# A change to a kernel

A Trainium2 kernel in raw Bass. Each change is traced through the code before it is run; then its result is given, and at the end why.

## The inputs

From the reference program:

~~~python
kernel_name = 'mk_flamingo_gated_d1_seqx_r4_a6f72b'
~~~

The reference program's inputs, by name, type and shape:

~~~text
x: float32 [4, 512, 512]
ctx_512: float32 [4, 512, 128]
g_xattn: float32 [1]
g_ffn: float32 [1]
L0_xattn_W_k: float32 [128, 128]
L0_xattn_b_k: float32 [128]
L0_xattn_ln_gamma: float32 [512]
L0_xattn_ln_beta: float32 [512]
L0_ffn_gate_weight: float32 [8, 512]
L0_ffn_w_gate: float32 [8, 352, 512]
L0_ffn_w_up: float32 [8, 352, 512]
L0_ffn_w_down: float32 [8, 512, 352]
L0_ffn_sw_gate: float32 [704, 512]
L0_ffn_sw_up: float32 [704, 512]
L0_ffn_sw_down: float32 [512, 704]
~~~

## The kernel

This version passes the check below. Parts that the changes do not touch are left out, as marked.

~~~python
import concourse.bass as bass
from concourse import mybir
from contextlib import ExitStack
B, I, H = 4, 512, 512
DC = 128
E, F, TOPK = 8, 352, 2
FS = 2 * F
P = 128
T = B * I
NTILE = T // P
NPAIR = NTILE // 2
HC = H // P
FC = -(-F // P)
FP = FC * P
GATE, UP, DOWN = 0, HC * F, 2 * HC * F
UNIT = DOWN + FC * H
EIGHTHS = 8
CHUNK = UNIT // EIGHTHS
EXPERT_CHUNKS = E * EIGHTHS
STAGES = 4
STEP_CHUNKS = (4, 7, 7, 7, 8, 8, 8, 15)
STEP_FIRST = tuple(sum(STEP_CHUNKS[:m]) for m in range(NPAIR))
PAIR = 2 * P
Q, L = 4, P // 4
THIRDS = 3
FULL = FS // P
HALF = FS - FULL * P
BLOCK = 2 * HC * PAIR
LAST_GATE = 2 * BLOCK
LAST_MIX = LAST_GATE + HC * P
LAST_UP = LAST_MIX + HC * P
SDOWN = LAST_UP + HC * P
SHARED = SDOWN + (FULL + 1) * H
SHARED_CHUNKS = 8
SCHUNK = SHARED // SHARED_CHUNKS
SHARED_UNITS = NPAIR * THIRDS
SLOT_TILES = (T * TOPK + E * (P - 1)) // P
TABLE = SLOT_TILES + 1
TAIL = 32
ROW = TAIL + 2 * H
SPAN = T + P
SLOT_ROWS = E * SPAN + P
LN_EPS, SIM_EPS = 1e-5, 1e-6
WSCALE = 256.0
def flamingo_block(nc, x, xT, ctxT, wkT, bk, gates, gamma, beta, gwT, ssrc, wsrc, out):
    fp32, fp16 = mybir.dt.float32, mybir.dt.float16
    i32, u32 = mybir.dt.int32, mybir.dt.uint32
    ALU, ACT, AX = mybir.AluOpType, mybir.ActivationFunctionType, mybir.AxisListType
    ds = bass.ds
    x1_d = nc.dram_tensor("x1_d", (T, H), fp32, kind="Internal").ap()
    slots_d = nc.dram_tensor("slots_d", (SLOT_ROWS, ROW // 2), fp32, kind="Internal").ap()
    def by_tile(ap):
        return ap[0:T, :].rearrange("(n p) d -> n p d", p=P)
# ... lines 54 to 56 left out
    with ctx:
        def sb(name, shape, dt):
            return ctx.enter_context(nc.sbuf_tensor(name, shape, dt))
        def pb(name, shape, dt):
            return ctx.enter_context(nc.psum_tensor(name, shape, dt))
        def sem(name):
            return ctx.enter_context(nc.semaphore(name))
        ws = sb("ws", [P, 2, SHARED], fp16)
        wr = sb("wr", [P, E, 2, UNIT], fp16)
        def overlay(expert, offset, words, dt=fp32):
            flat = wr[:, :, :, :].rearrange("p e s n -> p (e s n)")
            at = expert * 2 * UNIT + 2 * offset
            v = flat[:, at:at + 2 * words]
            return v if dt == fp16 else v.bitcast(dt)
# ... lines 71 to 80 left out
        def slot_rows(m, dt=fp16):
            per = ROW if dt == fp16 else ROW // 2
            return overlay(4 + 3 * (m // 4), m % 4 * ROW, ROW, dt).rearrange("p (t n) -> p t n", t=2, n=per)
        def halves(m, t):
            return slot_rows(m)[:, t, TAIL:ROW].rearrange("p (q s i) -> p q s i", q=Q, s=2)
# ... lines 86 to 88 left out
        slots_t = sb("slots_t", [P, 2, 2, HC, P], fp16)
# ... lines 90 to 96 left out
        rows = sb("rows", [P, 2, H], fp32)
        grouped = ring[:, 0, :, :, :, :].rearrange("p t s c n -> p t (s c n)")
        def by_quadrant(rows_ap):
            return rows_ap.rearrange("p (q i) -> p q i", q=Q)
# ... lines 101 to 137 left out
        before = sb("before", [P, 2 * NPAIR + 1, E], fp16)
# ... lines 139 to 143 left out
        first_slot = sb("first_slot", [P, 2, E], fp32)
        ranks = sb("ranks", [P, 2, E], fp32)
        chosen_rank = sb("chosen_rank", [P, 2, 2, E], fp32)
        slot_f = sb("slot_f", [P, 2, 2], fp32)
        slot_of = sb("slot_of", [P, NPAIR, 2, 2], i32)
        squares_out = slots_flat[:, 3 * P:3 * P + I].bitcast(mybir.dt.bfloat16)
        token_ids = sb("token_ids", [P, 2], i32)
        masked_exp = sb("masked_exp", [P, 2, TAIL // 2 - 1], fp32)
        meta = sb("meta", [P, 2, TAIL // 2], fp32)
        tile_count = sb("tile_count", [1, 2, E], i32)
        ends = sb("ends", [1, 4, E], fp32)
        iota_s = sb("iota_s", [1, TABLE], fp32)
        tab = slots_t[0:1, 0, 1, :, :].rearrange("p c n -> p (c n)").bitcast(fp32)[:, 0:3 * TABLE]\
            .rearrange("p (k s) -> p k s", k=3)
        tile_expert = sb("tile_expert", [1, TABLE], i32)
        tile_row = sb("tile_row", [1, TABLE], i32)
        shift = sb("shift", [1, 2, E + 1], fp32)
        misc = pb("misc", [P, 512], fp32)
        sim_ps = pb("sim_ps", [P, 2, 512], fp32)
        g_ps = pb("g_ps", [P, 512], fp32)
        u_ps = pb("u_ps", [P, 512], fp32)
        d_ps = pb("d_ps", [P, 2, 512], fp32)
        xt_ps = pb("xt_ps", [P, 2, HC, P], fp16)
        ht_v = sim_ps[:, 1, :].bitcast(fp16)[:, 0:2 * FP].rearrange("p (s c n) -> p s c n", s=2, c=FC)
        logits_ps = misc[:, 0:2 * E]
        ranks_ps = misc[:, 32:32 + 2 * E]
        totals_ps = misc[:, 64:64 + E]
        gate_ps = [g_ps[:, :], xt_ps[:, :, :, :].rearrange("p s c n -> p (s c n)").bitcast(fp32)]
        turn_ps = [d_ps[:, t, :].bitcast(fp16).rearrange("p (s c n) -> p s c n", s=2, c=HC) for t in range(2)]
        first_turn_ps = [xt_ps[:, :, :, :], turn_ps[1]]
        prep_ps = [misc[:, :], g_ps[:, :], u_ps[:, :], d_ps[:, 0, :]]
        past = sim_ps[0:1, 0, 0:TABLE * E].rearrange("p (s e) -> p s e", e=E)
        past_end = sim_ps[0:1, 1, 0:TABLE * E].rearrange("p (s e) -> p s e", e=E)
        wk_loaded, bk_loaded, gates_loaded = sem("wk_loaded"), sem("bk_loaded"), sem("gates_loaded")
        gamma_beta_loaded, router_loaded = sem("gamma_beta_loaded"), sem("router_loaded")
        ctx_loaded = [sem(f"ctx_loaded{b}") for b in range(B)]
        xt_loaded = [sem(f"xt_loaded{b}") for b in range(B)]
        shared_loaded = [sem(f"shared_loaded{i}") for i in range(SHARED_CHUNKS // 2)]
        x_loaded = [sem(f"x_loaded{r}") for r in range(2)]
        eighth_loaded = [sem(f"eighth_loaded{r}") for r in range(STAGES)]
        x1_stored = [sem(f"x1_stored{t}") for t in range(2)]
        x1_loaded = [sem(f"x1_loaded{t}") for t in range(2)]
        tokens_turned, tokens_in_psum = sem("tokens_turned"), sem("tokens_in_psum")
        out_stored = [sem(f"out_stored{t}") for t in range(2)]
        cleared, rows_added = sem("cleared"), sem("rows_added")
        slots_scattered = [sem(f"slots_scattered{g}") for g in range(2)]
        meta_loaded = [sem(f"meta_loaded{r}") for r in range(2)]
        slots_regrouped = [sem(f"slots_regrouped{r}") for r in range(2)]
        kv_ready, kv_transposed, xkv_ready = sem("kv_ready"), sem("kv_transposed"), sem("xkv_ready")
        first_xkv_ready, sims_ready = sem("first_xkv_ready"), sem("sims_ready")
        logits_ready, ranks_ready = sem("logits_ready"), sem("ranks_ready")
        gate_ready, up_ready, down_ready = sem("gate_ready"), sem("up_ready"), sem("down_ready")
        hidden_transposed = sem("hidden_transposed")
        kv_biased, kv_keys_out, xkv_out, columns_out = (
            sem("kv_biased"), sem("kv_keys_out"), sem("xkv_out"), sem("columns_out"))
        gates_tanh, tanh_ready, sims_exp, router_exp = (
            sem("gates_tanh"), sem("tanh_ready"), sem("sims_exp"), sem("router_exp"))
        tokens_normed, tokens_high, hidden_high = sem("tokens_normed"), sem("tokens_high"), sem("hidden_high")
        eighth_high, shared_high_made, sims_squared = sem("eighth_high"), sem("shared_high_made"), sem("sims_squared")
        vector_order, router_split = sem("vector_order"), sem("router_split")
        shared_low_made, kv_centred = sem("shared_low_made"), sem("kv_centred")
        sims_var_ready, sims_left, max_ready = sem("sims_var_ready"), sem("sims_left"), sem("max_ready")
        x1_ready, x1_var_ready, shift_ready = sem("x1_ready"), sem("x1_var_ready"), sem("shift_ready")
        gate_left, hidden_ready, hidden_left, tokens_left = (
            sem("gate_left"), sem("hidden_ready"), sem("hidden_left"), sem("tokens_left"))
        half_low, pad_cleared = sem("half_low"), sem("pad_cleared")
        rows_ready, logits_left, ranks_left = sem("rows_ready"), sem("logits_left"), sem("ranks_left")
        router_max_ready, counts_ready = sem("router_max_ready"), sem("counts_ready")
        slots_ready, tables_ready = sem("slots_ready"), sem("tables_ready")
        pool_order, constants_made = sem("pool_order"), sem("constants_made")
        sims_root, x1_root, hidden_low, tokens_low = sem("sims_root"), sem("x1_root"), sem("hidden_low"), sem("tokens_low")
        eighth_low = sem("eighth_low")
        dve_held, pool_held, sp_held = sem("dve_held"), sem("pool_held"), sem("sp_held")
        block = ctx.enter_context(nc.Block())
        def slot_steps(eng, step):
            for s in range(3):
                step(s, s % 2)
            with eng.Fori(1, SLOT_TILES // 2) as k:
                step(2 * k + 1, 1)
                step(2 * k + 2, 0)
            step(SLOT_TILES, 1)
        @block.sync
        def _(sp):
            def load(to, what, signal):
                sp.dma_start(to, what).then_inc(signal, 16)
# ... lines 229 to 248 left out
            def load_eighth(i):
                if i >= STAGES:
                    sp.wait_ge(eighth_low, i - STAGES + 1)
                sp.dma_start(stage[:, i % STAGES, :], wsrc[i]).then_inc(eighth_loaded[i % STAGES], 16)
            def store_x1(n):
                for t in range(2):
                    sp.wait_ge(x1_ready, 2 * n + t + 1)
                    sp.dma_start(x1_tiles[2 * n + t], x1_buf[:, t, :]).then_inc(x1_stored[t], 16)
            def load_x1(m, t):
                if m:
                    sp.wait_ge(out_stored[t], 16 * m)
                sp.wait_ge(x1_stored[t], 16 * (m + 1))
                sp.dma_start(rows[:, t, :], x1_tiles[2 * m + t]).then_inc(x1_loaded[t], 16)
            def store_out(m, t):
                sp.wait_ge(rows_ready, 2 * m + t + 1)
                sp.dma_start(out_tiles[2 * m + t], rows[:, t, :]).then_inc(out_stored[t], 16)
            def load_x(n):
                sp.wait_ge(tokens_low, 2 * n - 2)
                sp.dma_start(x_in[:, n % 2, :, :], x_pairs[n]).then_inc(x_loaded[n % 2], 16)
            def write_pads(e):
                sp.dma_start(slots_d[e * SPAN:e * SPAN + P, :], pad_row.bitcast(fp32)).then_inc(cleared, 16)
            def step(m):
                n, c = m + 1, STEP_CHUNKS[m]
                i = STEP_FIRST[m] + STAGES
                if m:
                    load_x1(m - 1, 0)
                    load_x1(m - 1, 1)
                store_x1(n)
                for u in range(c - 4):
                    load_eighth(i + u)
                if m:
                    store_out(m - 1, 0)
                if n + 2 < NPAIR:
                    load_x(n + 2)
                load_eighth(i + c - 4)
                if m:
                    store_out(m - 1, 1)
                load_eighth(i + c - 3)
                load_eighth(i + c - 2)
                if m == NPAIR - 2:
                    load_x1(m, 0)
                    load_x1(m, 1)
                load_eighth(i + c - 1)
                if 1 <= m <= 3:
                    for e in range(3 * m - 3, 3 * m):
                        write_pads(e)
            def load_meta(s, r):
                if not (isinstance(s, int) and s < 2):
                    sp.wait_ge(rows_added, 16 * (s - 1))
                row = sp.value_load(tile_row[0:1, ds(s, 1)], min_val=0, max_val=SLOT_ROWS - P)
                sp.dma_start(meta[:, r, :], slots_d[ds(row, P), 0:TAIL // 2]).then_inc(meta_loaded[r], 16)
            def regroup(s, r):
                if not (isinstance(s, int) and s < 2):
                    sp.wait_ge(tokens_left, s - 1)
                row = sp.value_load(tile_row[0:1, ds(s, 1)], min_val=0, max_val=SLOT_ROWS - P)
                for q in range(Q):
                    at = TAIL // 2 + q * H // Q
                    sp.dma_start(grouped[q * L:(q + 1) * L, r, :].bitcast(fp32).rearrange("j (b f) -> j b f", b=Q),
                                 slots_d[ds(row, P), at:at + H // Q].rearrange("(b j) f -> j b f", b=Q))\
                      .then_inc(slots_regrouped[r], 16)
            store_x1(0)
# ... lines 310 to 312 left out
            sp.wait_ge(constants_made, 10)
            sp.dma_start(out[T:T + P, :], pad_row[:, TAIL:ROW].bitcast(fp32)).then_inc(cleared, 16)
            for m in range(NPAIR - 1):
                step(m)
# ... lines 317 to 327 left out
            load_x1(NPAIR - 1, 1)
            sp.wait_ge(tables_ready, 1)
            sp.wait_ge(cleared, 16 * (E + 2))
            sp.wait_ge(slots_scattered[0], 64 * 4)
            sp.wait_ge(slots_scattered[1], 64 * 4)
# ... lines 333 to 343 left out
            regroup(4, 0)
            with sp.Fori(1, SLOT_TILES // 2 - 1) as k:
                load_meta(2 * k, 0)
                regroup(2 * k + 3, 1)
                load_meta(2 * k + 1, 1)
                regroup(2 * k + 4, 0)
            load_meta(SLOT_TILES - 3, 0)
            regroup(SLOT_TILES, 1)
            load_meta(SLOT_TILES - 2, 1)
            load_meta(SLOT_TILES - 1, 0)
            sp.wait_ge(out_stored[0], 16 * NPAIR)
            sp.wait_ge(out_stored[1], 16 * NPAIR)
            sp.wait_ge(rows_added, 16 * SLOT_TILES)
        @block.gpsimd
        def _(pool):
            pool.memset(id32, 0.0).then_inc(pool_order, 1)
            pool.memset(id16[:, :], 0.0).then_inc(pool_order, 1)
            pool.memset(ones[:, :], 1.0).then_inc(pool_order, 1)
            pool.memset(pad_row, 0.0).then_inc(pool_order, 1)
            pool.memset(masked_exp[:, :, :], 0.0).then_inc(pool_order, 1)
            pool.wait_ge(pool_order, 5)
            for m in (id32, id16[:, :]):
                pool.affine_select(out=m, in_=m, compare_op=ALU.not_equal, fill=1.0, base=0,
                                   pattern=[[-1, P]], channel_multiplier=1).then_inc(constants_made, 1)
            pool.affine_select(out=below[:, :], in_=ones[:, :], compare_op=ALU.is_gt, fill=0.0, base=0,
# ... lines 369 to 372 left out
            pool.iota(token_ids[:, :], [[P, 2]], base=0, channel_multiplier=1).then_inc(constants_made, 1)
            pool.iota(pad_row[:, 0:2].bitcast(i32), [[1, 1]], base=T, channel_multiplier=1).then_inc(constants_made, 1)
            pool.iota(tile_expert[:, :], [[1, TABLE]], base=0, channel_multiplier=0).then_inc(constants_made, 1)
            pool.memset(shift[:, 0, E:E + 1], float(E * SPAN)).then_inc(constants_made, 1)
            pool.wait_ge(constants_made, 10)
            def third_low_half(m, k):
                U = THIRDS * m + k
                pool.wait_ge(hidden_high, U + 1)
                if k < 2:
                    pool.tensor_tensor(hid_t[:, FULL + 2 * k:FULL + 2 * k + 2, :].rearrange("p c n -> p (c n)"),
                                       act_h[:, U % 2, :],
                                       hid_t[:, 2 * k:2 * k + 2, :].rearrange("p c n -> p (c n)"),
                                       ALU.subtract).then_inc(hidden_low, 1)
                else:
                    pool.tensor_tensor(hid_t[:, 2 * FULL - 1, :], act_h[:, U % 2, 0:PAIR], hid_t[:, FULL - 1, :],
                                       ALU.subtract).then_inc(hidden_low, 1)
            def hidden_low_half(U, p):
                pool.wait_ge(hidden_high, U + 1)
                pool.tensor_tensor(act_hl[:, p, 1, 0:F], act_h[:, p, 0:F], act_hl[:, p, 0, 0:F], ALU.subtract)\
                    .then_inc(hidden_low, 1)
            def root_sims(n):
                pool.wait_ge(sims_var_ready, n + 1)
                pool.tensor_tensor(sims_r[:, :], sims_q[:, :], half_m[:, :], ALU.pow).then_inc(sims_root, 1)
            def root_x1(n):
                pool.wait_ge(x1_var_ready, n + 1)
                pool.tensor_tensor(x1_r[:, :], x1_q[:, :], half_m[:, :], ALU.pow).then_inc(x1_root, 1)
            def tokens_low_half(n):
                for t in range(2):
                    pool.wait_ge(tokens_high, 2 * n + t + 1)
                    pool.tensor_tensor(halves(n, t)[:, :, 1, :], by_quadrant(x_in[:, n % 2, t, :]), halves(n, t)[:, :, 0, :],
                                       ALU.subtract).then_inc(tokens_low, 1)
            def scatter(m, t):
                pool.wait_ge(slots_ready, m + 1)
                pool.wait_ge(tokens_low, 2 * m + 2)
                for c in range(2):
                    pool.indirect_dma_start(
                        out=slots_d, out_offset=bass.IndirectOffsetOnAxis(slot_of[:, m, c, t:t + 1], 0),
                        in_=slot_rows(m, fp32)[:, t, :], in_offset=None).then_inc(slots_scattered[m // 4], 16)
            def step(m):
                n = m + 1
                if m:
                    third_low_half(m - 1, 2)
                root_x1(n)
                tokens_low_half(n)
                if m:
                    scatter(m - 1, 0)
                if n < NPAIR - 1:
                    root_sims(n + 1)
                third_low_half(m, 0)
                if m:
                    scatter(m - 1, 1)
                third_low_half(m, 1)
            root_sims(0)
            root_x1(0)
            root_sims(1)
            for m in range(NPAIR - 1):
                step(m)
            third_low_half(NPAIR - 2, 2)
            scatter(NPAIR - 2, 0)
            scatter(NPAIR - 2, 1)
            scatter(NPAIR - 1, 0)
            third_low_half(NPAIR - 1, 0)
            scatter(NPAIR - 1, 1)
            third_low_half(NPAIR - 1, 1)
            third_low_half(NPAIR - 1, 2)
            def slot_step(s, r):
                if not (isinstance(s, int) and s == SLOT_TILES):
                    hidden_low_half(SHARED_UNITS + s, r)
                if not (isinstance(s, int) and s == 0):
                    pool.wait_ge(rows_ready, NTILE + s)
                    if isinstance(s, int) and s == 1:
                        pool.wait_ge(out_stored[0], 16 * NPAIR)
                        pool.wait_ge(out_stored[1], 16 * NPAIR)
                    else:
                        pool.wait_ge(rows_added, 16 * (s - 1))
                    pool.sem_inc(pool_held, 1)
                    pool.indirect_dma_start(
                        out=out, out_offset=bass.IndirectOffsetOnAxis(meta[:, 1 - r, 0:1].bitcast(i32), 0),
                        in_=rows[:, 1 - r, :], in_offset=None, compute_op=ALU.add).then_inc(rows_added, 16)
            slot_steps(pool, slot_step)
        @block.scalar
        def _(act):
            def prep_kv(b):
                if b == 0:
                    act.wait_ge(bk_loaded, 16)
                act.wait_ge(kv_ready, b + 1)
                act.activation(kv_t[:, b, :], prep_ps[b], ACT.Identity, bias=bk_sb[:, 0:1],
                               accum_out=ksum[:, b:b + 1]).then_inc(kv_biased, 1)
            def prep_keys(b):
                act.wait_ge(kv_transposed, b + 1)
                if b >= 2:
                    act.wait_ge(xkv_ready, b - 1)
                act.activation(kv_keys[b % 2].rearrange("p c d -> p (c d)"), prep_ps[b], ACT.Copy)\
                   .then_inc(kv_keys_out, 1)
            def prep_xkv(b):
                act.wait_ge(xkv_ready, b + 1)
                cols = slice(2 * P, I) if b == 0 else slice(0, I)
                act.activation(xkv_t[:, b, cols], prep_ps[b][:, cols], ACT.Copy).then_inc(xkv_out, 1)
            def square_sims(n):
                for t in range(2):
                    act.wait_ge(sims_ready, 2 * n + t + 1)
                    if n:
                        act.wait_ge(sims_var_ready, n)
                    act.wait_ge(sims_squared, 2 * n + t)
                    act.activation(squares_out, sim_ps[:, t, :], ACT.Square, accum_out=sims_squares[:, t:t + 1])\
                       .then_inc(sims_squared, 1)
            def exp_sims(n):
                act.wait_ge(max_ready, n + 1)
                for t in range(2):
                    act.activation(x1_buf[:, t, :], x1_buf[:, t, :], ACT.Exp, bias=neg_max[:, t:t + 1],
                                   accum_out=esum[:, t:t + 1]).then_inc(sims_exp, 1)
            def exp_router(m):
                act.wait_ge(router_max_ready, m + 1)
                for t in range(2):
                    act.activation(router_e[:, t, :], logits[:, t, :], ACT.Exp, bias=neg_top[:, t:t + 1], scale=1.0 / WSCALE,
                                   accum_out=router_sum[:, t:t + 1]).then_inc(router_exp, 1)
# ... lines 489 to 499 left out
            def tokens_out(n, t):
                act.wait_ge(tokens_in_psum, 2 * n + t + 1)
                if n > 1:
                    act.wait_ge(up_ready, THIRDS * (n - 1))
                    act.wait_ge(logits_ready, n - 1)
                act.activation(ring[:, n % 2, t, :, :, :], turn_ps[t] if n else first_turn_ps[t], ACT.Copy).then_inc(tokens_turned, 1)
            def shared_high(c):
                act.wait_ge(shared_loaded[c // 2], 16)
                act.activation(ws[:, 0, c * SCHUNK:(c + 1) * SCHUNK], stage_s[:, c, :], ACT.Copy, scale=WSCALE)\
                   .then_inc(shared_high_made, 1)
# ... lines 510 to 527 left out
            def third_tanh(m, k):
                U = THIRDS * m + k
                act.wait_ge(gate_ready, U + 1)
                if U > 1:
                    act.wait_ge(hidden_low, U - 1)
                    if k == 1:
                        act.wait_ge(half_low, m)
                act.activation(act_h[:, U % 2, :], gate_ps[U % 2], ACT.Tanh, scale=0.5 / WSCALE).then_inc(tanh_ready, 1)
            def third_high(m, k):
                U = THIRDS * m + k
# ... lines 538 to 546 left out
            def mlp_act(U, p):
                act.wait_ge(gate_ready, U + 1)
                act.wait_ge(hidden_low, U - 1)
                if isinstance(U, int) and U == SHARED_UNITS + 1:
                    act.wait_ge(half_low, NPAIR)
                act.activation(act_h[:, p, 0:F], g_ps[:, 0:F], ACT.Tanh, scale=0.5 / WSCALE).then_inc(tanh_ready, 1)
                act.wait_ge(hidden_ready, U + 1)
                act.activation(act_hl[:, p, 0, 0:F], act_h[:, p, 0:F], ACT.Copy).then_inc(hidden_high, 1)
            def step(m):
                n, i, c = m + 1, STEP_FIRST[m], STEP_CHUNKS[m]
                split_eighth(i)
                third_tanh(m, 0)
                if m == 0:
                    prep_keys(3)
                for u in range(1, c - 4):
                    split_eighth(i + u)
                norm(n)
                if m == 0:
                    prep_xkv(3)
                if n + 1 < NPAIR:
                    square_sims(n + 1)
                third_high(m, 0)
                split_eighth(i + max(c - 4, 1))
                third_tanh(m, 1)
                for u in range(max(c - 3, 2), c - 1):
                    split_eighth(i + u)
                tokens_out(n, 0)
                third_high(m, 1)
                third_tanh(m, 2)
                tokens_out(n, 1)
                if n + 1 < NPAIR:
                    exp_sims(n + 1)
                exp_router(m)
                third_high(m, 2)
                split_eighth(i + c - 1)
# ... lines 582 to 631 left out
            def slot_step(s, r):
                if not (isinstance(s, int) and s == SLOT_TILES):
                    mlp_act(SHARED_UNITS + s, r)
            slot_steps(act, slot_step)
        @block.vector
        def _(dve):
            chain = {"n": 0}
            def tick(ins):
                chain["n"] += 1
                ins.then_inc(vector_order, 1)
            def settle():
                dve.wait_ge(vector_order, chain["n"])
# ... lines 644 to 648 left out
            def center(b):
                dve.wait_ge(kv_biased, b + 1)
                tick(dve.tensor_scalar(kmean[:, b:b + 1], ksum[:, b:b + 1], -1.0 / I, None, ALU.mult))
                settle()
                dve.tensor_scalar(kv_t[:, b, :], kv_t[:, b, :], kmean[:, b:b + 1], None, ALU.add).then_inc(kv_centred, 1)
            def router_weights():
                dve.wait_ge(router_loaded, 16)
                tick(dve.tensor_scalar(router_hl[:, 0, :, :], router_w[:, :, :], WSCALE, None, ALU.mult))
                settle()
                dve.scalar_tensor_tensor(router_hl[:, 1, :, :].rearrange("p c e -> p (c e)"),
                                         router_w[:, :, :].rearrange("p c e -> p (c e)"), WSCALE,
                                         router_hl[:, 0, :, :].rearrange("p c e -> p (c e)"),
                                         ALU.mult, ALU.subtract).then_inc(router_split, 1)
            def shared_low(c):
                dve.wait_ge(shared_high_made, c + 1)
                at, to = c * SCHUNK, (c + 1) * SCHUNK
                if c < SHARED_CHUNKS - 1:
                    dve.scalar_tensor_tensor(ws[:, 1, at:to], stage_s[:, c, :], WSCALE, ws[:, 0, at:to],
                                             ALU.mult, ALU.subtract).then_inc(shared_low_made, 1)
                else:
                    last = SHARED - H
                    dve.scalar_tensor_tensor(ws[:, 1, at:last], stage_s[:, c, 0:last - at], WSCALE, ws[:, 0, at:last],
                                             ALU.mult, ALU.subtract).then_inc(shared_low_made, 1)
                    dve.scalar_tensor_tensor(ws[0:HALF, 1, last:to], stage_s[0:HALF, c, last - at:SCHUNK], WSCALE,
                                             ws[0:HALF, 0, last:to], ALU.mult, ALU.subtract).then_inc(shared_low_made, 1)
            def weight_low(i):
                dve.wait_ge(eighth_high, i + 1)
                w = wr[:, i // EIGHTHS, :, (i % EIGHTHS) * CHUNK:(i % EIGHTHS + 1) * CHUNK]
                dve.scalar_tensor_tensor(w[:, 1, :], stage[:, i % STAGES, :], WSCALE, w[:, 0, :],
                                         ALU.mult, ALU.subtract).then_inc(eighth_low, 1)
            def third_gate(m, k):
                U = THIRDS * m + k
                dve.wait_ge(tanh_ready, U + 1)
                if k < 2:
                    dve.scalar_tensor_tensor(act_h[:, U % 2, :], act_h[:, U % 2, :], 1.0, gate_ps[U % 2],
                                             ALU.add, ALU.mult).then_inc(gate_left, 1)
                else:
                    half = act_h[0:HALF, U % 2, PAIR:2 * PAIR]
# ... lines 687 to 692 left out
            def third_hidden(m, k):
                U = THIRDS * m + k
                dve.wait_ge(gate_left, U + 1)
                dve.wait_ge(up_ready, U + 1)
                if k < 2:
                    dve.scalar_tensor_tensor(act_h[:, U % 2, :], act_h[:, U % 2, :], 0.5 / WSCALE ** 2, u_ps[:, :],
                                             ALU.mult, ALU.mult).then_inc(hidden_ready, 1)
                else:
                    dve.scalar_tensor_tensor(act_h[:, U % 2, 0:PAIR], act_h[:, U % 2, 0:PAIR], 0.5 / WSCALE ** 2,
                                             u_ps[:, 0:PAIR], ALU.mult, ALU.mult).then_inc(hidden_ready, 1)
            def half_low_half(m):
                U = THIRDS * m + 2
                dve.wait_ge(hidden_high, U + 1)
                dve.tensor_tensor(hid_t[HALF:P, 2 * FULL, :], act_h[0:HALF, U % 2, PAIR:2 * PAIR],
                                  hid_t[0:HALF, 2 * FULL, :], ALU.subtract).then_inc(half_low, 1)
            def mlp_hidden(U, p):
                dve.wait_ge(tanh_ready, U + 1)
                dve.scalar_tensor_tensor(act_h[:, p, 0:F], act_h[:, p, 0:F], 1.0, g_ps[:, 0:F], ALU.add, ALU.mult)\
                   .then_inc(gate_left, 1)
                dve.wait_ge(gate_left, U + 1)
                dve.wait_ge(up_ready, U + 1)
                dve.scalar_tensor_tensor(act_h[:, p, 0:F], act_h[:, p, 0:F], 0.5 / WSCALE ** 2, u_ps[:, 0:F],
                                         ALU.mult, ALU.mult).then_inc(hidden_ready, 1)
            def hidden_out(s, p):
                dve.wait_ge(hidden_transposed, s + 1)
                dve.tensor_copy(act_t[:, p, :, :, :], ht_v).then_inc(hidden_left, 1)
            def shared_out(m, t):
                dve.wait_ge(down_ready, 2 * m + t + 1)
                dve.wait_ge(x1_loaded[t], 16 * (m + 1))
                dve.scalar_tensor_tensor(rows[:, t, :], d_ps[:, t, :], ffn_gate[:, 0:1], rows[:, t, :], ALU.mult, ALU.add)\
                   .then_inc(rows_ready, 1)
            def attention_x_stats(n):
                dve.wait_ge(x_loaded[n % 2], 16 * (n // 2 + 1))
                for t in range(2):
                    tick(dve.bn_stats(stats_x[:, t, :], x_in[:, n % 2, t, :]))
            def attention_scale(n):
                settle()
                for t in range(2):
                    tick(dve.bn_aggr(moments_x[:, t, :], stats_x[:, t, :]))
                settle()
                tick(dve.tensor_scalar(x_term[:, :], moments_x[:, :, 1], LN_EPS, SIM_EPS * H, ALU.add, ALU.mult))
                settle()
                dve.wait_ge(sims_squared, 2 * n + 2)
                dve.scalar_tensor_tensor(sims_q[:, :], sims_squares[:, :], 1.0 / I, x_term[:, :], ALU.mult, ALU.add)\
                   .then_inc(sims_var_ready, 1)
# ... lines 738 to 747 left out
            def attention_top(n):
                for t in range(2):
                    dve.wait_ge(sims_left, 2 * n + t + 1)
                    tick(dve.tensor_tensor_reduce(out=x1_buf[:, t, :], in0=x1_buf[:, t, :], in1=beta_b, scale=1.0,
                                                  scalar=-3.0e38, op0=ALU.add, op1=ALU.max,
                                                  accum_out=sims_max[:, t:t + 1]))
                settle()
                dve.tensor_scalar(neg_max[:, :], sims_max[:, :], -1.0, None, ALU.mult).then_inc(max_ready, 1)
            def attention_add(n):
                dve.wait_ge(sims_exp, 2 * n + 2)
                tick(dve.reciprocal(rsum[:, :], esum[:, :]))
                settle()
                tick(dve.tensor_scalar(coef[:, :], rsum[:, :], gates_t[:, 0:1], None, ALU.mult))
                settle()
                for t in range(2):
                    dve.scalar_tensor_tensor(x1_buf[:, t, :], x1_buf[:, t, :], coef[:, t:t + 1], x_in[:, n % 2, t, :],
                                             ALU.mult, ALU.add).then_inc(x1_ready, 1)
            def attention_var(n):
                for t in range(2):
                    dve.wait_ge(x1_ready, 2 * n + t + 1)
                    tick(dve.bn_stats(stats_x1[:, t, :], x1_buf[:, t, :]))
                settle()
                for t in range(2):
                    tick(dve.bn_aggr(moments_x1[:, t, :], stats_x1[:, t, :]))
                settle()
                dve.tensor_scalar(x1_q[:, :], moments_x1[:, :, 1], LN_EPS, None, ALU.add).then_inc(x1_var_ready, 1)
            def attention_norm(n):
                dve.wait_ge(x1_root, n + 1)
                dve.scalar_tensor_tensor(x1_shift[:, :], moments_x1[:, :, 0], -1.0, x1_r[:, :], ALU.mult, ALU.mult)\
                   .then_inc(shift_ready, 1)
            def first_tokens_low(t):
                dve.wait_ge(tokens_high, t + 1)
                dve.tensor_tensor(halves(0, t)[:, :, 1, :], by_quadrant(x_in[:, 0, t, :]), halves(0, t)[:, :, 0, :],
                                  ALU.subtract).then_inc(tokens_low, 1)
            def route_choose(m):
                dve.wait_ge(logits_ready, m + 1)
# ... lines 784 to 788 left out
                for t in range(2):
                    tick(dve.max_index(top8_at[:, t, :], top8[:, t, :], logits[:, t, :]))
                dve.tensor_scalar(neg_top[:, :], top8[:, :, 0], -1.0 / WSCALE, None, ALU.mult).then_inc(router_max_ready, 1)
                settle()
                tick(dve.tensor_copy(choice[:, :, :], top8_at[:, :, 0:2]))
# ... lines 794 to 801 left out
                settle()
                dve.tensor_tensor(before[:, 2 * m + 2, :], before[:, 2 * m + 1, :], both[:, 1, :], ALU.add).then_inc(counts_ready, 1)
            def route_place(m):
                dve.wait_ge(ranks_ready, m + 1)
                dve.tensor_tensor(ranks[:, :, :].rearrange("p t e -> p (t e)"), ranks_ps,
                                  first_slot[:, :, :].rearrange("p t e -> p (t e)"), ALU.add).then_inc(ranks_left, 1)
                dve.wait_ge(router_exp, 2 * m + 2)
                tick(dve.tensor_tensor(masked_exp[:, :, 0:E], router_e[:, :, :], both[:, :, :], ALU.mult))
# ... lines 810 to 823 left out
                dve.tensor_tensor(slot_rows(m, fp32)[:, :, 1:TAIL // 2], masked_exp[:, :, :],
                                  probs_rsum[:, :].unsqueeze(2).broadcast_to((P, 2, TAIL // 2 - 1)), ALU.mult).then_inc(slots_ready, 1)
            def slot_tables():
                tick(dve.tensor_scalar(tile_count[:, 0, :], totals_ps[0:1, :], float(P - 1), None, ALU.add))
# ... lines 828 to 844 left out
                tick(dve.tensor_tensor(shift[:, 1, 0:E], shift[:, 0, 1:E + 1], shift[:, 0, 0:E], ALU.subtract))
                tick(dve.tensor_reduce(tab[:, 0, :], past, AX.X, ALU.add))
                settle()
                tick(dve.tensor_tensor(past_end, past, shift[:, 1:2, 0:E].broadcast_to((1, TABLE, E)), ALU.mult))
                tick(dve.tensor_scalar(tile_expert[:, :], tab[:, 0, :], float(E - 1), None, ALU.min))
                settle()
                tick(dve.tensor_reduce(tab[:, 1, :], past_end, AX.X, ALU.add))
                settle()
                tick(dve.scalar_tensor_tensor(tab[:, 2, :], iota_s[:, :], float(P), tab[:, 1, :], ALU.mult, ALU.add))
                settle()
                dve.tensor_scalar(tile_row[:, :], tab[:, 2, :], shift[:, 0, 0:1], float(E * SPAN), ALU.add, ALU.min)\
                   .then_inc(tables_ready, 1)
            def step(m):
                n, q, i, c = m + 1, m + 2, STEP_FIRST[m], STEP_CHUNKS[m]
                attention_add(n)
                third_gate(m, 0)
                if m:
                    half_low_half(m - 1)
                weight_low(i)
                if m == 0:
                    shared_low(4)
                attention_var(n)
                third_hidden(m, 0)
                attention_norm(n)
                if m == 0:
                    shared_low(5)
                for u in range(1, c - 4):
                    weight_low(i + u)
                if q < NPAIR:
                    attention_x_stats(q)
                if m:
                    route_place(m - 1)
                    shared_out(m - 1, 0)
                if q < NPAIR:
                    attention_scale(q)
                weight_low(i + max(c - 4, 1))
                if m:
                    shared_out(m - 1, 1)
                third_gate(m, 1)
                if q < NPAIR:
                    attention_logits(q)
                third_hidden(m, 1)
                route_choose(m)
                for u in range(max(c - 3, 2), c - 2):
                    weight_low(i + u)
                if q < NPAIR:
                    attention_top(q)
                if m == 0:
                    shared_low(6)
                if m == NPAIR - 2:
                    route_place(m)
                third_gate(m, 2)
                weight_low(i + c - 2)
                third_hidden(m, 2)
                if m == 0:
                    shared_low(7)
                weight_low(i + c - 1)
# ... lines 902 to 928 left out
            def slot_tokens_out(s, r):
                if not (isinstance(s, int) and s == 0):
                    dve.wait_ge(up_ready, SHARED_UNITS - 1 + s)
                dve.wait_ge(slots_regrouped[r], 64 * (s // 2 + 1) if isinstance(s, int) else 32 * (s - r) + 64)
                dve.transpose(slots_t[:, r, :, :, :].rearrange("p s c (b j) -> p b (s c) j", b=Q),
                              grouped[:, r, :].rearrange("p (b k j) -> p b k j", b=Q, j=L)).then_inc(tokens_left, 1)
# ... lines 935 to 948 left out
            weight_low(i + 6)
            weight_low(i + 7)
            third_gate(m, 1)
            weight_low(i + 8)
            third_hidden(m, 1)
            slot_tables()
            third_gate(m, 2)
            third_hidden(m, 2)
            weight_low(i + 9)
            half_low_half(m)
            weight_low(i + 10)
            weight_low(i + 11)
            slot_tokens_out(0, 0)
            weight_low(i + 12)
            weight_low(i + 13)
            shared_out(m, 0)
            weight_low(i + 14)
            dve.wait_ge(eighth_low, EXPERT_CHUNKS)
            dve.memset(act_hl[:, :, :, F:FP], 0.0).then_inc(pad_cleared, 1)
            def slot_step(s, r):
                U = SHARED_UNITS + s
                if not (isinstance(s, int) and s == 0):
                    hidden_out(s - 1, 1 - r)
                if not (isinstance(s, int) and s == SLOT_TILES):
                    slot_tokens_out(s + 1, 1 - r)
                    mlp_hidden(U, r)
                if isinstance(s, int) and s == 0:
                    return
                e = dve.value_load(tile_expert[0:1, ds(s - 1, 1)], min_val=0, max_val=E - 1)
                dve.wait_ge(meta_loaded[1 - r], 16 * ((s - 1) // 2 + 1) if isinstance(s, int) else 8 * (s + r))
                dve.sem_inc(dve_held, 1)
                dve.wait_ge(down_ready, NTILE + s)
                if isinstance(s, int) and s < 3:
                    dve.wait_ge(out_stored[s - 1], 16 * NPAIR)
                else:
                    dve.sem_inc(dve_held, 1)
                    dve.wait_ge(rows_added, 16 * (s - 2))
                    dve.sem_inc(dve_held, 1)
                w = meta[:, 1 - r, ds(e + 1, 1)]
                dve.tensor_scalar(rows[:, 1 - r, :], d_ps[:, 1 - r, :], w, ffn_gate[:, 0:1], ALU.mult, ALU.mult)\
                   .then_inc(rows_ready, 1)
            shared_out(m, 1)
            dve.wait_ge(tables_ready, 1)
            slot_steps(dve, slot_step)
        @block.tensor
        def _(pe):
            PRODUCTS = ((0, 0), (0, 1), (1, 0))
            UP_FIRST = 1
            def prep_kv(b):
                pe.wait_ge(ctx_loaded[b], 16)
                pe.matmul(prep_ps[b], wk_sb, ctx_t[:, b, :], start=True, stop=True).then_inc(kv_ready, 1)
            def prep_keys(b):
                pe.wait_ge(kv_centred, b + 1)
                for c in range(HC):
                    mm = pe.transpose(prep_ps[b][:, c * P:(c + 1) * P], kv_t[:, b, c * P:(c + 1) * P], id32)
                mm.then_inc(kv_transposed, 1)
            def prep_xkv(b):
                pe.wait_ge(kv_keys_out, b + 1)
                pe.wait_ge(xt_loaded[b], 16)
                cols = slice(2 * P, I) if b == 0 else slice(0, I)
                for c in range(HC):
                    mm = pe.matmul(prep_ps[b][:, cols], kv_keys[b % 2][:, c, :], x_t[b][:, c, cols],
                                   start=(c == 0), stop=(c == HC - 1))
                mm.then_inc(xkv_ready, 1)
            def first_columns():
                pe.wait_ge(kv_keys_out, 1)
                pe.wait_ge(xt_loaded[0], 16)
                for c in range(HC):
                    mm = pe.matmul(d_ps[:, 0, 0:2 * P], kv_keys[0][:, c, :], x_t[0][:, c, 0:2 * P],
                                   start=(c == 0), stop=(c == HC - 1))
                mm.then_inc(first_xkv_ready, 1)
# ... lines 1020 to 1055 left out
            def router_ranks(m):
                pe.wait_ge(counts_ready, m + 1)
                pe.matmul(ranks_ps, below[:, :], both[:, :, :].rearrange("p t e -> p (t e)"), start=True, stop=False)
                mm = pe.matmul(ranks_ps, ones[:, :], before[:, 2 * m:2 * m + 2, :].rearrange("p t e -> p (t e)"),
                               start=False, stop=True)
                if m == NPAIR - 1:
                    mm = pe.matmul(totals_ps, ones[:, :], before[:, 2 * NPAIR, :], start=True, stop=True)
                mm.then_inc(ranks_ready, 1)
            def pair_block(m, ps, at, stride):
                for c in range(HC):
                    for i, (a, b) in enumerate(PRODUCTS):
                        mm = pe.matmul(ps, ws[:, b, at + c * stride:at + c * stride + P], ring[:, m % 2, :, a, c, :],
                                       start=(c == 0 and i == 0), stop=(c == HC - 1 and i == 2))
                return mm
            def third_gate(m, k):
                U = THIRDS * m + k
# ... lines 1072 to 1082 left out
            def third_up(m, k):
                U = THIRDS * m + k
# ... lines 1085 to 1096 left out
                def chunk(j, first):
                    for i, (a, b) in enumerate(PRODUCTS):
                        mm = pe.matmul(d_ps[:, t, :], hid_t[:, a * FULL + j, cols],
                                       ws[:, b, SDOWN + j * H:SDOWN + (j + 1) * H], start=(first and i == 0), stop=False)
# ... lines 1101 to 1118 left out
            def step(m):
                third_gate(m, 0)
                third_up(m, 0)
                if m:
                    pair_down(m - 1, 0)
                    pair_down(m - 1, 1)
                else:
                    prep_keys(3)
                    sims(2)
                router_logits(m)
                if m == 0:
                    prep_xkv(3)
                third_gate(m, 1)
                third_up(m, 1)
                turn_tokens(m + 1, 0)
                third_gate(m, 2)
                turn_tokens(m + 1, 1)
                if m == NPAIR - 2:
                    router_ranks(m)
                if m + 3 < NPAIR:
                    sims(m + 3)
                third_up(m, 2)
                if m < NPAIR - 2:
                    router_ranks(m)
            def warm(count):
                for _ in range(count):
                    pe.matmul(gate_ps[1][:, 0:P], id16[:, :], id16[:, :], start=True, stop=True)
# ... lines 1146 to 1169 left out
            def up_or_gate(ps, at, xs, w, chunks=range(HC)):
                for c in chunks:
                    for i, (a, b) in enumerate(PRODUCTS):
                        mm = pe.matmul(ps[:, 0:F], xs[:, a, c, :], w[:, b, at + c * F:at + (c + 1) * F],
                                       start=(c == 0 and i == 0), stop=(c == HC - 1 and i == 2))
                return mm
            def transpose_hidden(s, p):
                pe.wait_ge(hidden_low, SHARED_UNITS + s + 1)
                for h in range(2):
                    for c in range(FC):
                        mm = pe.transpose(ht_v[:, h, c, :], act_hl[:, p, h, c * P:(c + 1) * P], id16[:, :])
                mm.then_inc(hidden_transposed, 1)
            def slot_down(s, p, w):
                pe.wait_ge(rows_ready, NTILE - 1 + s)
                pe.wait_ge(hidden_left, s + 1)
                for c in range(FC):
                    for i, (a, b) in enumerate(PRODUCTS):
                        mm = pe.matmul(d_ps[:, p, :], act_t[:, p, a, c, :], w[:, b, DOWN + c * H:DOWN + (c + 1) * H],
                                       start=(c == 0 and i == 0), stop=(c == FC - 1 and i == 2))
                mm.then_inc(down_ready, 1)
            def expert(s):
                e = pe.value_load(tile_expert[0:1, ds(s, 1)], min_val=0, max_val=E - 1)
                return wr[:, ds(e, 1), :, :].rearrange("p a s n -> p (a s) n")
# ... lines 1193 to 1203 left out
            pair_down(m, 1)
            pe.wait_ge(tables_ready, 1)
            pe.wait_ge(eighth_low, EXPERT_CHUNKS)
            def slot_step(s, r):
                U = SHARED_UNITS + s
                last, first = isinstance(s, int) and s == SLOT_TILES, isinstance(s, int) and s == 0
                if not last:
                    w = expert(s)
                    pe.wait_ge(tokens_left, s + 1)
                    pe.wait_ge(hidden_ready, U)
                    up_or_gate(g_ps, GATE, slots_t[:, r, :, :, :], w).then_inc(gate_ready, 1)
                    up_or_gate(u_ps, UP, slots_t[:, r, :, :, :], w, range(UP_FIRST))
                if not first:
                    transpose_hidden(s - 1, 1 - r)
                if not last:
                    up_or_gate(u_ps, UP, slots_t[:, r, :, :, :], w, range(UP_FIRST, HC)).then_inc(up_ready, 1)
                if not first:
                    slot_down(s - 1, 1 - r, expert(s - 1))
            slot_steps(pe, slot_step)
_OUTS = [((T + P, H), "float32")]
def kernel(**inputs):
# ... lines 1225 to 1228 left out
    def by_row(m):
        return m.T.reshape(HC, P, m.shape[0]).transpose(1, 0, 2)
    def expert(gate, up, down):
        parts = [m.T.reshape(Q, HC, L, F).transpose(0, 2, 1, 3).reshape(P, HC * F) for m in (gate, up)]
        d = np.zeros((FP, H), down.dtype)
        d[0:F] = down.T
        parts.append(d.reshape(FC, P, H).transpose(1, 0, 2).reshape(P, FC * H))
        return np.concatenate(parts, axis=1)
# ... lines 1237 to 1266 left out
    for name in arrays:
        arrays[name] = np.ascontiguousarray(arrays[name])
        args.append(nc.dram_tensor(name, arrays[name].shape, mybir.dt.from_np(arrays[name].dtype),
                                   kind="ExternalInput").ap())
    shape, dtype = _OUTS[0]
    args.append(nc.dram_tensor("out", shape, mybir.dt.from_np(np.dtype(dtype)), kind="ExternalOutput").ap())
# ... lines 1273 to 1276 left out
~~~

## The check

Each version is built for the chip and then run in the instruction-level simulator with its race detector on. The run must end, and the outputs must be finite and agree with the reference within bounds. A version can fail by a data race, a semaphore race, a deadlock, NaN or inf, wrong values, a read of memory that it has not written, or a refusal by the build. The simulator fills memory that was never written with NaN and refuses most reads of bytes that still belong to an earlier tile.

## Change 1, to the kernel above

~~~diff
--- before.py
+++ after.py
@@ -153,10 +153,11 @@
         tile_count = sb("tile_count", [1, 2, E], i32)
         ends = sb("ends", [1, 4, E], fp32)
         iota_s = sb("iota_s", [1, TABLE], fp32)
-        tab = slots_t[0:1, 0, 1, :, :].rearrange("p c n -> p (c n)").bitcast(fp32)[:, 0:3 * TABLE]\
-            .rearrange("p (k s) -> p k s", k=3)
+        tab = slots_t[0:1, 0, 1, :, :].rearrange("p c n -> p (c n)").bitcast(fp32)[:, 0:6 * TABLE]\
+            .rearrange("p (k s) -> p k s", k=6)
         tile_expert = sb("tile_expert", [1, TABLE], i32)
         tile_row = sb("tile_row", [1, TABLE], i32)
+        add_after = sb("add_after", [1, 2, TABLE], i32)
         shift = sb("shift", [1, 2, E + 1], fp32)
         misc = pb("misc", [P, 512], fp32)
         sim_ps = pb("sim_ps", [P, 2, 512], fp32)
@@ -185,7 +186,8 @@
         x1_loaded = [sem(f"x1_loaded{t}") for t in range(2)]
         tokens_turned, tokens_in_psum = sem("tokens_turned"), sem("tokens_in_psum")
         out_stored = [sem(f"out_stored{t}") for t in range(2)]
-        cleared, rows_added = sem("cleared"), sem("rows_added")
+        cleared = sem("cleared")
+        rows_added = [sem(f"rows_added{r}") for r in range(2)]
         slots_scattered = [sem(f"slots_scattered{g}") for g in range(2)]
         meta_loaded = [sem(f"meta_loaded{r}") for r in range(2)]
         slots_regrouped = [sem(f"slots_regrouped{r}") for r in range(2)]
@@ -209,7 +211,7 @@
         half_low, pad_cleared = sem("half_low"), sem("pad_cleared")
         rows_ready, logits_left, ranks_left = sem("rows_ready"), sem("logits_left"), sem("ranks_left")
         router_max_ready, counts_ready = sem("router_max_ready"), sem("counts_ready")
-        slots_ready, tables_ready = sem("slots_ready"), sem("tables_ready")
+        slots_ready, tables_ready, order_ready = sem("slots_ready"), sem("tables_ready"), sem("order_ready")
         pool_order, constants_made = sem("pool_order"), sem("constants_made")
         sims_root, x1_root, hidden_low, tokens_low = sem("sims_root"), sem("x1_root"), sem("hidden_low"), sem("tokens_low")
         eighth_low = sem("eighth_low")
@@ -294,7 +296,7 @@
                         write_pads(e)
             def load_meta(s, r):
                 if not (isinstance(s, int) and s < 2):
-                    sp.wait_ge(rows_added, 16 * (s - 1))
+                    sp.wait_ge(rows_added[r], 8 * (s - r) + 16)
                 row = sp.value_load(tile_row[0:1, ds(s, 1)], min_val=0, max_val=SLOT_ROWS - P)
                 sp.dma_start(meta[:, r, :], slots_d[ds(row, P), 0:TAIL // 2]).then_inc(meta_loaded[r], 16)
             def regroup(s, r):
@@ -353,7 +355,8 @@
             load_meta(SLOT_TILES - 1, 0)
             sp.wait_ge(out_stored[0], 16 * NPAIR)
             sp.wait_ge(out_stored[1], 16 * NPAIR)
-            sp.wait_ge(rows_added, 16 * SLOT_TILES)
+            sp.wait_ge(rows_added[0], 16 * (SLOT_TILES // 2 + 2))
+            sp.wait_ge(rows_added[1], 16 * (SLOT_TILES // 2 + 1))
         @block.gpsimd
         def _(pool):
             pool.memset(id32, 0.0).then_inc(pool_order, 1)
@@ -427,6 +430,8 @@
             root_sims(1)
             for m in range(NPAIR - 1):
                 step(m)
+            for p in range(2):
+                pool.sem_inc(rows_added[p], 16)
             third_low_half(NPAIR - 2, 2)
             scatter(NPAIR - 2, 0)
             scatter(NPAIR - 2, 1)
@@ -435,20 +440,24 @@
             scatter(NPAIR - 1, 1)
             third_low_half(NPAIR - 1, 1)
             third_low_half(NPAIR - 1, 2)
+            pool.wait_ge(order_ready, 1)
             def slot_step(s, r):
                 if not (isinstance(s, int) and s == SLOT_TILES):
                     hidden_low_half(SHARED_UNITS + s, r)
                 if not (isinstance(s, int) and s == 0):
+                    earlier = [pool.value_load(add_after[0:1, p, ds(s - 1, 1)], min_val=16, max_val=16 * TABLE)
+                               for p in range(2)]
                     pool.wait_ge(rows_ready, NTILE + s)
                     if isinstance(s, int) and s == 1:
                         pool.wait_ge(out_stored[0], 16 * NPAIR)
                         pool.wait_ge(out_stored[1], 16 * NPAIR)
-                    else:
-                        pool.wait_ge(rows_added, 16 * (s - 1))
+                    for p in range(2):
+                        pool.sem_inc(pool_held, 1)
+                        pool.wait_ge(rows_added[p], earlier[p])
                     pool.sem_inc(pool_held, 1)
                     pool.indirect_dma_start(
                         out=out, out_offset=bass.IndirectOffsetOnAxis(meta[:, 1 - r, 0:1].bitcast(i32), 0),
-                        in_=rows[:, 1 - r, :], in_offset=None, compute_op=ALU.add).then_inc(rows_added, 16)
+                        in_=rows[:, 1 - r, :], in_offset=None, compute_op=ALU.add).then_inc(rows_added[1 - r], 16)
             slot_steps(pool, slot_step)
         @block.scalar
         def _(act):
@@ -854,6 +863,25 @@
                 settle()
                 dve.tensor_scalar(tile_row[:, :], tab[:, 2, :], shift[:, 0, 0:1], float(E * SPAN), ALU.add, ALU.min)\
                    .then_inc(tables_ready, 1)
+            def slot_order():
+                numbers = tab[:, 4:6, :].bitcast(i32)
+                counts_b = ends[:, 0:1, :].broadcast_to((1, TABLE, E))
+                tick(dve.tensor_tensor(past_end, past, counts_b, ALU.mult))
+                settle()
+                tick(dve.tensor_reduce(tab[:, 3, :], past_end, AX.X, ALU.add))
+                settle()
+                tick(dve.tensor_tensor(tab[:, 1, :], iota_s[:, :], tab[:, 3, :], ALU.subtract))
+                settle()
+                tick(dve.scalar_tensor_tensor(tab[:, 2, :], tab[:, 0, :], float(E), tab[:, 1, :], ALU.is_ge, ALU.mult))
+                settle()
+                for p in range(2):
+                    tick(dve.scalar_tensor_tensor(numbers[:, p, :], tab[:, 2, :], float(1 - p), tab[:, 3, :],
+                                                  ALU.add, ALU.add))
+                settle()
+                tick(dve.tensor_scalar(numbers, numbers, 1, None, ALU.arith_shift_right))
+                settle()
+                dve.tensor_scalar(add_after[:, :, :], numbers, 16.0, 16.0, ALU.mult, ALU.add)\
+                   .then_inc(order_ready, 1)
             def step(m):
                 n, q, i, c = m + 1, m + 2, STEP_FIRST[m], STEP_CHUNKS[m]
                 attention_add(n)
@@ -958,6 +986,7 @@
             half_low_half(m)
             weight_low(i + 10)
             weight_low(i + 11)
+            slot_order()
             slot_tokens_out(0, 0)
             weight_low(i + 12)
             weight_low(i + 13)
@@ -982,7 +1011,7 @@
                     dve.wait_ge(out_stored[s - 1], 16 * NPAIR)
                 else:
                     dve.sem_inc(dve_held, 1)
-                    dve.wait_ge(rows_added, 16 * (s - 2))
+                    dve.wait_ge(rows_added[1 - r], 8 * (s + r))
                     dve.sem_inc(dve_held, 1)
                 w = meta[:, 1 - r, ds(e + 1, 1)]
                 dve.tensor_scalar(rows[:, 1 - r, :], d_ps[:, 1 - r, :], w, ffn_gate[:, 0:1], ALU.mult, ALU.mult)\
~~~

### Trace

1. The hunks, in order.
   - `tab` grows from 3 to 6 rows of TABLE inside `slots_t[0:1, 0, 1]`, and `add_after` [1, 2, TABLE] i32 is new.
   - `rows_added` becomes two semaphores by parity, and `order_ready` is new.
   - `load_meta` waits `rows_added[r] >= 8*(s-r)+16`, and SP's final wait is split in two.
   - Pool increments both `rows_added` by 16, then waits `order_ready`. In `slot_step` it loads two thresholds and waits on both semaphores before the add, which increments `rows_added[1 - r]`.
   - DVE gains `slot_order()` and calls it before `slot_tokens_out(0, 0)`.
   - DVE's rows wait becomes `rows_added[1 - r] >= 8*(s+r)`.

2. Sizes. SLOT_TILES = (4096 + 1016)//128 = 39 and TABLE = 40. `slot_steps` runs s = 0, 1, 2, then k = 1..18 gives s = 3..38, then s = 39 with r = 1. The add in step s is tile s-1, parity 1-r. There are 20 even tiles (0..38) and 19 odd ones. With the base of 16 the final values are 336 and 320. SP waits 16*(19+2) = 336 and 16*(19+1) = 320, which match.

3. Does `load_meta` wait for the last user of its buffer? Tile s reuses the buffer of tile s-2.
   - s = 2, r = 0: wait 32 = base + tile 0.
   - s = 3, r = 1: wait 32 = base + tile 1.
   - s = 20: wait 176 = base + 10 even tiles (0..18).
   - s = 38: wait 320 = base + 19 even tiles (0..36).
   
   Each is exact. DVE's read of `w` for tile s-2 precedes that add through `rows_ready`.

4. Does DVE wait for tile s-3 before overwriting `rows[:, 1-r]`?
   - s = 3, r = 1: 32, tile 0 done.
   - s = 4, r = 0: 32, tile 1 done.
   - s = 20, r = 0: 160 = base + 9 odd tiles (1..17).
   - s = 39, r = 1: 320 = base + 19 even tiles, through 36.
   
   Steps 1 and 2 keep the `out_stored` waits. No early write is possible.

5. Could two adds in flight share one semaphore, so that a partial count meets a wait? The Trainium skill's DMA page gives this hazard. Add j+2 needs `rows_ready` from DVE, which first waited for add j's full 16. So each parity has at most one add in flight. The base increment precedes every add in Pool's own program, and the smallest SP or DVE wait is 32, so the base alone never passes it.

6. The same skill page advises that a DMA semaphore be 0 at first DMA use. Here it is 16. The sum stays a multiple of 16, nothing waits on an intermediate value, and the first add increments from a settled 16. Whether the build objects is not shown, so this stays a small uncertainty.

7. Which adds may now overlap in `out`? `tab[:, 0]` is the unclipped sum of `past`, the expert number. If `ends[:, 0]` holds tile counts per expert, `tab[:, 3]` is N, the first tile index of the expert. `tab[:, 1]` = s - N, and `tab[:, 2]` keeps that only where the expert number is at least 8. So a real tile uses N and a spare tile uses s. The additions of 1-p and the shift give (N+1)>>1 even tiles and N>>1 odd tiles.
   - N = 0: (0, 0), thresholds (16, 16), already met.
   - N = 5: 3 even (0, 2, 4) and 2 odd (1, 3), thresholds (64, 48).
   - Spare s = 38: 19 and 19, thresholds (320, 320).
   
   All are within min 16 and max 640, and all count adds already issued, so no cycle arises.

8. Can two tiles of one expert name the same output row? A token chooses two different experts, so it occurs once per expert. `write_pads` fills the first P rows of a span with ids T..T+127. Tiles advance by P rows, so with fewer than 128 pads per expert only its first tile can hold them. Different experts share token and pad rows, but step 7 makes the later expert wait for every earlier tile. Spare tiles all read the pad rows at E*SPAN, and each waits for all tiles before it. The skill's warning about accumulates losing updates concerns the same bytes; overlapping adds here touch different rows. The placement arithmetic is partly unseen in `slot_tables` and `route_place`.

9. Are the inputs of `slot_order` alive? `past` is `sim_ps` bank 0 and `past_end` is bank 1. The next printed user is `ht_v` in bank 1, written by `transpose_hidden(0, ...)`. That needs `hidden_low` for slot 0, after `mlp_hidden` on DVE, later in the same queue. `tab[:, 0]` is not overwritten. `slot_tables` ends by reading `tab[:, 2]`; the new write there comes after later instructions and several `settle()` calls on a strict FIFO engine. The writer of `ends[:, 0]` is in left-out lines of `slot_tables`, so its meaning is not confirmed.

10. RAW inside `slot_order`: product, settle, reduce, settle, subtract, settle, masked product, settle, two sums, settle, shift, settle, final write. Each consumer follows a settle. The final write increments `order_ready`, and Pool waits for it before its first `value_load`. `order_ready` needs only DVE progress, and Pool has issued its scatters and third halves before blocking.

11. Operand legality. `past * counts_b` has one PSUM input and an fp32 PSUM output, like the existing `shift` product. The shift works on an i32 view in raw-bit mode with an integer immediate. The last op is fp32 arithmetic on small integers and is exact. `numbers` is written as i32 before it is read.

12. Space. The row `slots_t[0:1, 0, 1]` has 512 fp16 = 256 fp32 words, and 6*40 = 240 fit. It ends at fp16 offset 992 if flattened in order. `squares_out` reaches 896, but the sims squares finished long before. `slot_tokens_out(0, 0)` overwrites the region only after `slot_order` on DVE. Other views from lines 90 to 96 are not printed. `add_after` adds 320 bytes per partition; the total cannot be formed.

13. Is `out` ready for tile 1 when it no longer waits for tile 0's add? Step 1 on Pool waits both `out_stored` at 16*NPAIR, and step 2 follows it in program order. The pad rows of `out` are covered by `cleared` on SP before the meta loads.

14. Weighing. The riskiest access is the overlapping accumulate into `out`; `pool.wait_ge(rows_added[p], earlier[p])`, with thresholds from the expert's first tile, closes it. Remaining doubts are `ends[:, 0]`, the nonzero start of a DMA semaphore, and unseen space. No printed line leads to a failure, so a pass is forecast.

Verdict before the run: it passes the check (chance of passing: 77 in 100).

### Result

The version failed with a data race.

~~~text
RaceCondition: Single-core race (core 0)
WRITE(slots_t) without proper synchronization with prior op READ(slots_t) which is DVE instruction #568, but this WRITE is only synchronized with DVE instructions through #567.
Prior Instruction I-2832 : DVE TensorScalarPtr wait:S[vector_order]>=298 out=[dt.int32@add_after_set:[[80, 1], [1, 80]]] in=[dt.int32@slots_t_set+416:[[1024, 1], [1, 80]], 16, 16] op0=AluOpType.mult reverse0=False op1=AluOpType.add reverse1=False apply_transpose=False is_tensor_scalar_addr=False is_scalar_tensor_tensor=False is_tensor_tensor_scan=False negate_second_output=False  update:S[order_ready]++1
Current Instruction I-2834 : DVE StreamTranspose wait:S[slots_regrouped0]>=64 out=[dt.float16@slots_t_set:[[2048, 128], [32, 4], [128, 8], [1, 32]]] in=[dt.float16@ring_set:[[4096, 128], [1, 1024]]]  update:S[tokens_left]++1
~~~

## Trying a fix

The prior READ is the last operation of `slot_order`, which writes `add_after` from `numbers`. Its `slots_t+416` is word 256 + 4*40, and its 80 words end at 495. The current WRITE is the transpose of `slot_tokens_out(0, 0)`, which covers 1024 fp16, words 0 to 511. The wait `vector_order>=298` belongs to the reader and covers the shift, #567. The writer waits only `slots_regrouped0>=64`, so nothing covers #568. Step 12 took DVE queue order as enough. The added call `slot_order()` directly before the transpose exposes this. The older last read, in `slot_tables`, is followed by `third_gate` and the `gate_left` wait of `third_hidden`. DVE must wait for `order_ready`, which #568 already increments; placed inside `slot_order`, that wait protects whatever follows.

~~~diff
--- before.py
+++ after.py
@@ -883,4 +883,5 @@
                 dve.tensor_scalar(add_after[:, :, :], numbers, 16.0, 16.0, ALU.mult, ALU.add)\
                    .then_inc(order_ready, 1)
+                dve.wait_ge(order_ready, 1)
             def step(m):
                 n, q, i, c = m + 1, m + 2, STEP_FIRST[m], STEP_CHUNKS[m]
~~~

The only increment of `order_ready` comes from #568, so the transpose cannot start before that read has finished. The wait needs nothing but earlier DVE work and consumes no count, so Pool's wait still passes and no cycle forms. The remaining risk lies past the first stop: the overlapping accumulates into `out`, the meaning of `ends[:, 0]`, and the thresholds on `rows_added`. Their printed arithmetic holds, so a pass is likelier than not. Chance of passing: 77 in 100.

The patched version stopped with an error in the simulator.

~~~text
RuntimeError: Attempt to update semaphore #132 rows_added0 in software dma but it must start at 0 and instead its value is 16
~~~

### A second try, on top of the first

The first fault is gone: the run no longer reports the race on `slots_t` and stops at a rule that it hid. A semaphore updated by a software DMA must start at 0, and `rows_added0` holds 16. The 16 comes from the added `pool.sem_inc(rows_added[p], 16)`, ahead of the first add; step 6 left this open. `rows_added1` has the same slip. Dropping the base would let thresholds be 0, below the `min_val=16` of Pool's `value_load`, and would change the other counts. So the base should stay and come from a Pool DMA that starts each semaphore at 0. Copying `id16`, finished before `constants_made` reaches 10, into a new DRAM tensor that nothing reads supplies it. Every add waits for at least 16 on both semaphores, so both bases land first.

~~~diff
--- before.py
+++ after.py
@@ -50,4 +50,5 @@
     x1_d = nc.dram_tensor("x1_d", (T, H), fp32, kind="Internal").ap()
     slots_d = nc.dram_tensor("slots_d", (SLOT_ROWS, ROW // 2), fp32, kind="Internal").ap()
+    base_d = nc.dram_tensor("base_d", (2, P, P), fp16, kind="Internal").ap()
     def by_tile(ap):
         return ap[0:T, :].rearrange("(n p) d -> n p d", p=P)
@@ -432,5 +433,5 @@
                 step(m)
             for p in range(2):
-                pool.sem_inc(rows_added[p], 16)
+                pool.dma_start(base_d[p], id16[:, :]).then_inc(rows_added[p], 16)
             third_low_half(NPAIR - 2, 2)
             scatter(NPAIR - 2, 0)
~~~

Each semaphore now starts at 0 and reaches 16 by a DMA, so all thresholds and the final 336 and 320 stay as they were. The two copies write separate halves of `base_d`, read a finished constant and take no SBUF. New risks are the plain Pool DMA sharing a semaphore with the accumulates, and that the adds themselves have not yet run: their overlap in `out` or the value of `ends[:, 0]` may still fail. Chance of passing: 72 in 100.

The patched version passed the check.

The last run confirms both repairs together: the race is gone, both `rows_added` semaphores start at 0, and the outputs agree with the reference; the patched version was not run on a chip. The writer of `ends[:, 0]` is still in left-out lines, so the pass supports its reading as tile counts, but no printed line shows it. The patch cures both faults and keeps the whole change. It adds two small DMA copies, a DRAM tensor and a DVE wait before the transpose. The second repair was never tested without the first.

## Why change 1 failed

A DVE write after an earlier DVE compute instruction's read of the same bytes needs a completion wait or an explicit drain; the first message sets this rule, and queue order does not supply one. Before the change, the `gate_left` wait stood between the last read of `tab`, in `slot_tables`, and the transpose; the read added by `slot_order` comes after that wait.

The second rule comes from the simulator's error, and the Trainium skill's DMA page agrees: a semaphore that a software DMA updates must be 0 at its first DMA use. A base count set by `sem_inc` before the first DMA breaks this rule; one that a Pool DMA supplies keeps it.

Harm from the first fault on a chip is unclear. The Trainium skill's VectorE page measures a same-engine read-after-write as stale and says the pipeline flush is not a visibility fence. That does not settle a write after a read.

The trace in hindsight. Step 12 went wrong: "`slot_tokens_out(0, 0)` overwrites the region only after `slot_order` on DVE". It took issue order as completion order. Step 10 had noted that the final write increments `order_ready`, but looked only at consumers inside `slot_order` and at Pool, never at who next writes the bytes that this last instruction reads.

Step 9 reached a sound result for `tab[:, 2]`, but the `settle()` calls after later DVE instructions close it, with the `gate_left` wait; the strict FIFO that it also names does not.

Step 6 named the rule that the second message enforces, then set it aside as "a small uncertainty" because the sum stays a multiple of 16. The start value itself is what is checked: the run with only the first repair stopped there, so the version had two faults. Step 14's "No printed line leads to a failure" was therefore false twice. The counts in steps 2 to 4 hold, and the patched version keeps them.

To carry over. When a helper using scratch overlaid on a live buffer is inserted before that buffer's next writer, check that the helper's last reader has a completion wait or an explicit drain before that write, even on the same DVE queue. An increment meant for another engine does not serve by itself: DVE needs a wait that covers the read, such as on that increment or on the count of a later DVE compute instruction, or an explicit drain. And when a semaphore that a software DMA updates needs a base count, let a Pool DMA supply it, so that the semaphore starts at 0.
